# A change to a kernel

A Trainium2 kernel in raw Bass. Each change is traced through the code before it is run; then its result is given, and at the end why.

## The inputs

From the reference program:

~~~python
kernel_name = 'mk_audio_tower_d2_tok_audfeat768_r4_f1310f'
~~~

The reference program's inputs, by name, type and shape:

~~~text
x: float32 [16, 512, 192]
L0_tok_w_qkv: float32 [576, 192]
L0_tok_b_qkv: float32 [576]
L0_tok_w_proj: float32 [192, 192]
L0_tok_b_proj: float32 [192]
L0_attn_qkv_w: float32 [576, 192]
L0_attn_qkv_b: float32 [576]
L0_attn_qkv_B: float32 [576, 192]
L0_attn_proj_w: float32 [192, 192]
L0_attn_proj_b: float32 [192]
L0_attn_proj_B: float32 [192, 192]
L0_ffn_ln1_g: float32 [192]
L0_ffn_ln1_b: float32 [192]
L0_ffn_qkv_w: float32 [192, 576]
L0_ffn_proj_w: float32 [192, 192]
L0_ffn_proj_b: float32 [192]
L0_ffn_ln2_g: float32 [192]
L0_ffn_ln2_b: float32 [192]
L0_ffn_gate_w: float32 [192, 8]
L0_ffn_gate_b: float32 [8]
L0_ffn_w1: float32 [8, 192, 768]
L0_ffn_b1: float32 [8, 768]
L0_ffn_w2: float32 [8, 768, 192]
L0_ffn_b2: float32 [8, 192]
L1_attn_w_qkv: float32 [576, 192]
L1_attn_w_proj: float32 [192, 192]
L1_attn_b_proj: float32 [192]
L1_ffn_w1: float32 [768, 192]
L1_ffn_b1: float32 [768]
L1_ffn_w2: float32 [192, 768]
L1_ffn_b2: float32 [192]
~~~

## The kernel

This version passes the check below. Parts that the changes do not touch are left out, as marked.

~~~python
from contextlib import ExitStack
import numpy as np
import concourse.bass as bass
from concourse import mybir
from concourse.alu_op_type import AluOpType as ALU
ACT = mybir.ActivationFunctionType
F32 = mybir.dt.float32
BF16 = mybir.dt.bfloat16
I32 = mybir.dt.int32
U32 = mybir.dt.uint32
X = mybir.AxisListType.X
P = 128
B = 16
N_IN = 512
C = 192
HEADS = 12
HD = C // HEADS
# ... lines 18 to 20 left out
HC = C // 2
GROUPS = 3
EXPERTS = 8
HIDDEN = 768
HT = HIDDEN // P
T = B * P
TG = 512
NG = T // TG
LN_EPS = 1e-5
SCALE = float(HD) ** -0.5
OT_REG = 0.1
SINKHORN_ITERS = 10
DIAG_VAL = 1000.0
Q_EPS = 1e-8
ROUND = 12582912.0
STREAMS = 2
# ... lines 37 to 44 stand in the diff
    "vhi": [("at", "ff", "l1")],
    "probs": [("tok1", "at", "ff", "l1")],
    **{k: [("tok", "at", "ff", "l1")] for k in ("pv", "rec", "on", "oturned", "onT", "proj")},
    **{k: [("at", "ff", "l1")] for k in ("biased", "h")},
}
LAYOUT = [
    ("tok_w", HC, 2 * 3 * C), ("tok_b", P, 3 * C), ("tok_pw", HC, 2 * C), ("tok_pb", P, C),
    ("at_w", HC, 2 * 3 * C), ("at_b", P, 3 * C), ("at_pw", HC, 2 * C), ("at_pb", P, C),
    ("ff_w", HC, 2 * 3 * C), ("ff_pw", HC, 2 * C), ("ff_pb", P, C), ("ln1_g", HC, 2), ("ln1_b", HC, 2),
    ("ln2_g", HC, 2), ("ln2_b", HC, 2), ("gate_w", HC, 2 * EXPERTS), ("gate_b", P, EXPERTS),
    ("b1", P, EXPERTS * HT), ("b2", EXPERTS, C),
    ("l1_w", HC, 2 * 3 * C), ("l1_pw", HC, 2 * C), ("l1_pb", P, C),
    ("q_b1", P, HT), ("q_b2", P, C), ("q_w1", P, HT * C), ("q_w2", HC, 2 * HIDDEN),
]
OFFSET = {}
# ... lines 60 to 64 left out
def build(nc, x, packed, w1, w2, out):
    with ExitStack() as ctx:
# ... lines 67 to 76 left out
        def after(name, n):
            return sem(name), n + B * shared(name)[1]
        def sem(name):
            name = shared(name)[0]
            if name not in sems:
                sems[name] = ctx.enter_context(nc.semaphore(name))
            return sems[name]
        ps = [ctx.enter_context(nc.psum_tensor(f"ps{s}", [P, 4, 512], F32)) for s in range(STREAMS)]
        consts = sb("consts", [P, PACKED])
        def const(name):
            at, rows, cols = OFFSET[name]
            return consts[0:rows, at:at + cols]
        def chunks(name):
            return const(name).rearrange("p (c n) -> p c n", c=2)
        ident = sb("ident", [P, P])
# ... lines 92 to 97 left out
        hs = sb("hs", [P, B, C])
        featT = sb("featT", [HC, 2, T])
        logits = sb("logits", [P, B, EXPERTS])
        cw = sb("cw", [P, B, EXPERTS])
# ... lines 102 to 109 left out
        small = sb("small", [P, 96])
        allstats = sb("allstats", [P, B, 6])
        meanvar = sb("meanvar", [P, B, 2])
        rstd = sb("rstd", [P, B])
        newton = sb("newton", [P, B])
        varp = sb("varp", [P, B])
        x3 = sb("x3", [P, B, C])
# ... lines 117 to 122 left out
        gw = sb("gw", [P, B, 4])
# ... lines 124 to 127 left out
        bufs = []
# ... lines 129 to 172 left out
        def loaded(eng):
# ... lines 174 to 176 left out
            eng.wait_ge(sem("pads_ready"), 2 * STREAMS + 1)
        block = ctx.enter_context(nc.Block())
        def dve_stats(dve, part, s, n, keep):
            b = bufs[s]
            nc.vector.bn_stats(b.stats[:, 0:6], b.t1).then_inc(sem(f"{part}_stats"), 1)
            nc.vector.tensor_copy(keep, b.t1).then_inc(sem(f"{part}_kept"), 1)
# ... lines 183 to 194 left out
        def dve_normalize(dve, pre, s, n, src, dst):
            nc.vector.tensor_scalar(dst, src, meanvar[:, bass.ds(n - 1, 1), 0:1].rearrange("p o c -> p (o c)"),
                                    rstd[:, bass.ds(n - 1, 1)], ALU.subtract, ALU.mult).then_inc(
                                        sem(f"{pre}_xn"), 1)
        def pe_turn(pe, wait, done, s, n, src, bank):
            pe.wait_ge(*after(wait, n))
            for c in range(2):
                last = nc.tensor.transpose(ps[s][0:HC, bank, c * P:(c + 1) * P],
                                           src[:, c * HC:(c + 1) * HC], ident[:, :])
            last.then_inc(sem(done), 1)
        def act_turned(act, wait, done, s, n, dst, bank, gain=None, bias=None):
            act.wait_ge(*after(wait, n))
            if gain is None:
                nc.scalar.activation(dst, ps[s][0:HC, bank, 0:2 * P].rearrange("p (c n) -> p c n", c=2),
                                     ACT.Copy).then_inc(sem(done), 1)
                return
            for c in range(2):
                last = nc.scalar.activation(dst[:, c, :], ps[s][0:HC, bank, c * P:(c + 1) * P], ACT.Identity,
                                            bias=bias[:, c:c + 1], scale=gain[:, c:c + 1])
            last.then_inc(sem(done), 1)
        def at_pe_qkv(pe, pre, s, n, w):
            pe.wait_ge(*after(f"{pre}_xT", n))
            xT = bufs[s].xT
# ... lines 218 to 251 left out
        def at_act_qk(act, pre, s, n):
# ... lines 253 to 257 left out
            nc.scalar.activation(b.qT, flat[:, 0:GROUPS * P].rearrange("p (g n) -> p g n", g=GROUPS),
                                 ACT.Copy).then_inc(sem(f"{pre}_qkT"), 1)
# ... lines 260 to 262 left out
        TOK_PV = 300
# ... lines 264 to 288 left out
        def act_exp(act, pre, s, n):
            act.wait_ge(*after(f"{pre}_shifted", n))
            nc.scalar.activation(bufs[s].p, bufs[s].p, ACT.Exp, scale=SCALE).then_inc(sem(f"{pre}_probs"), 1)
# ... lines 292 to 297 left out
        def act_probs(act, pre, s, n):
            act.wait_ge(*after(f"{pre}_pturned", n))
            nc.scalar.activation(bufs[s].pT[:, 0:8 * P],
                                 ps[s][:, 0:2, :].rearrange("p b n -> p (b n)"),
                                 ACT.Copy).then_inc(sem(f"{pre}_pT_a"), 1)
# ... lines 303 to 305 left out
        def at_act_probs(act, pre, s, n):
            act.wait_ge(*after(f"{pre}_pturned", n))
            nc.scalar.activation(bufs[s].pT_hi, ps[s][:, 0:3, :].rearrange("p b n -> p (b n)"),
                                 ACT.Copy).then_inc(sem(f"{pre}_pT_hi"), 1)
        def at_dve_probs(dve, pre, s, n):
            dve.wait_ge(*after(f"{pre}_pT_hi", n))
            nc.vector.tensor_tensor(bufs[s].pT_lo, ps[s][:, 0:3, :].rearrange("p b n -> p (b n)"),
                                    bufs[s].pT_hi, ALU.subtract).then_inc(sem(f"{pre}_pT_lo"), 1)
# ... lines 314 to 324 left out
        def dve_softmax_norm(dve, pre, s, n, at=0):
# ... lines 326 to 348 left out
        def sinkhorn_stages(eng, stage):
            stage(None, None, (0, 1))
            stage(None, (0, 1), (1, 2))
            with eng.Fori(0, B - 3, 2) as i:
# ... lines 353 to 356 left out
        def both(step, n0, *args):
            for s in range(STREAMS):
                step(s, n0 + s, *args)
        @block.sync
        def _(sp):
            sp.dma_start(consts[:, :], packed[:, :]).then_inc(sem("consts_loaded"), 16)
            for s in range(STREAMS):
                sp.dma_start(bufs[s].xT, x[s]).then_inc(sem(f"tok_x{s}"), 16)
            with sp.Fori(0, B - 2 * STREAMS + 1, STREAMS) as i:
                for s in range(STREAMS):
                    sp.wait_ge(sem("tok_v"), i + s + 1)
                    sp.dma_start(bufs[s].xT, x[bass.ds(i + s + STREAMS, 1), :, :, :].rearrange(
# ... lines 369 to 372 left out
            with sp.Fori(0, EXPERTS - 3, 2) as e:
                for k in range(2):
                    sp.wait_ge(sem("moe_w_lo"), e + k + 1)
                    sp.dma_start(ew1[k], w1[bass.ds(e + k + 2, 1), :, :, :].rearrange(
                        "o p c n -> (o p) c n")).then_inc(sem(f"moe_w1_{k}"), 16)
                    sp.dma_start(ew2[k], w2[bass.ds(e + k + 2, 1), :, :, :].rearrange(
                        "o p c n -> (o p) c n")).then_inc(sem(f"moe_w2_{k}"), 16)
            sp.wait_ge(sem("result"), 1)
            for w in range(WINDOWS):
                sp.dma_start(out.rearrange("b (q w) c -> w q b c", w=WINDOWS)[w],
                             hs[w * WQ:(w + 1) * WQ, :, :]).then_inc(sem("stored"), 16)
            sp.wait_ge(sem("stored"), 16 * WINDOWS)
        flat_arena = arena[:, :, :].rearrange("p s n -> p (s n)")
# ... lines 386 to 391 stand in the diff
        W_SET = 2 * HIDDEN + HT * C
        w_at = 3 * HT * TG
        w1_parts = [[bf(w_at + k * W_SET + part * HIDDEN, HIDDEN)[0:HC, :].rearrange("p (c n) -> p c n", c=2)
                     for part in range(2)] for k in range(2)]
        w2_parts = [[bf(w_at + k * W_SET + 2 * HIDDEN + part * HT * C // 2, HT * C // 2).rearrange(
            "p (m n) -> p m n", m=HT) for part in range(2)] for k in range(2)]
        assert w_at + 2 * W_SET <= STREAMS * ARENA
        feat_hi, feat_lo = (featT[:, :, :].rearrange("p c n -> p (c n)").bitcast(BF16)[
            :, part * 2 * T:(part + 1) * 2 * T].rearrange("p (c n) -> p c n", c=2) for part in range(2))
        q_at = HT * T
        wq1T = bf(q_at, HT * P)[0:HC, :].rearrange("p (c n) -> p c n", c=2)
        wq2T = bf(q_at + HT * P, HT * C // 2).rearrange("p (m n) -> p m n", m=HT)
        q_end = q_at + HT * P + HT * C // 2
        w1_s = flat_arena[:, q_end:q_end + HT * C].rearrange("p (m n) -> p m n", m=HT)
        w1_q = bf(q_end + HT * C, HT * C // 2).rearrange("p (m n) -> p m n", m=HT)
        w2_q = bf(q_end + HT * C + HT * C // 2, HIDDEN)[0:HC, :].rearrange("p (c n) -> p c n", c=2)
        q_end2 = q_end + HT * C + HT * C // 2 + HIDDEN
        csb = flat_arena[0:HC, q_end2:q_end2 + 2 * P].rearrange("p (c n) -> p c n", c=2)
        sw2b = flat_arena[0:HC, q_end2 + 2 * P:q_end2 + 4 * P].rearrange("p (c n) -> p c n", c=2)
        assert q_end2 + 4 * P <= STREAMS * ARENA
        oq = flat_arena[:, q_end:q_end + B * C].rearrange("p (b n) -> p b n", b=B)
        wmax = flat_arena[:, q_end2 + 4 * P:q_end2 + 4 * P + C]
        assert q_end2 + 4 * P + C <= STREAMS * ARENA
        @block.gpsimd
        def _(pool):
            nc.gpsimd.memset(ident[:, :], 0.0).then_inc(sem("mask_zero"), 1)
# ... lines 418 to 428 left out
            for m, fill in ((ident, 1.0), (identb, 1.0), (diag_one, float(np.exp(SCALE) - 1.0))):
                nc.gpsimd.affine_select(out=m[:, :], in_=m[:, :], compare_op=ALU.not_equal, fill=fill, base=0,
                                        pattern=[[-1, P]], channel_multiplier=1).then_inc(sem("masks_ready"), 1)
            nc.gpsimd.affine_select(out=diag_off[:, :, :], in_=diag_off[:, :, :], compare_op=ALU.not_equal,
                                    fill=-DIAG_VAL, base=0, pattern=[[0, GROUPS], [-1, P]],
# ... lines 434 to 439 stand in the diff
                pe.wait_ge(sem("moe_gelu"), e * (NG * HT) + k * NG * HT + q + 1)
                for c in range(2):
                    for w, x in ((0, feat_hi), (0, feat_lo), (1, feat_hi)):
                        last = nc.tensor.matmul(ps[0][:, q % 4, :], w1_parts[k][w][:, c, m * P:(m + 1) * P],
                                                x[:, c, g * TG:(g + 1) * TG], start=(c == 0 and w == 0 and x is feat_hi),
                                                stop=(c == 1 and w == 1))
                last.then_inc(sem("moe_hidden"), 1)
        def moe_down(pe, e, k, g):
            pe.wait_ge(sem("moe_he_lo"), e * (NG * HT) + k * NG * HT + (g + 1) * HT + HT)
            for t in range(4):
                pe.wait_ge(sem("moe_added"), e * B + k * B + g * 4 + t + 1)
                for m in range(HT):
                    for h, w in ((he_hi, 0), (he_hi, 1), (he_lo, 0)):
                        last = nc.tensor.matmul(ps[1][:, t, 0:C], h[g % 2][:, m, t * P:(t + 1) * P],
                                                w2_parts[k][w][:, m, :], start=(m == 0 and w == 0 and h is he_hi),
                                                stop=(m == HT - 1 and h is he_lo))
                last.then_inc(sem("moe_out"), 1)
        def experts(eng, expert):
            with eng.Fori(0, EXPERTS - 3, 2) as e:
                expert(e, 0, True)
                expert(e, 1, True)
            expert(EXPERTS - 2, 0, True)
            expert(EXPERTS - 2, 1, False)
        @block.tensor
        def _(pe):
            loaded(pe)
            tok_w, tok_pw = chunks("tok_w"), chunks("tok_pw")
# ... lines 467 to 469 left out
            def tok_product(s, n, part):
                xT = bufs[s].xT
# ... lines 472 to 479 left out
            def tok_q(s, n):
                pe.wait_ge(sem(f"tok_x{s}"), (n - (1 + s)) * (16 // STREAMS) + 16)
                tok_product(s, n, 0)
            def tok_k(s, n):
                if not isinstance(n, int):
                    pe.wait_ge(*after("tok_h", n - STREAMS))
# ... lines 486 to 494 left out
            def tok_turn_k(s, n):
                pe.wait_ge(*after("tok_vpad", n))
                b = bufs[s]
                for g in range(GROUPS):
                    for t in range(STRIDE):
                        at = (1 + t) * HEADS + 4 * g
# ... lines 501 to 522 left out
            def tok_pv(s, n, half):
# ... lines 524 to 527 left out
                for l in range(6):
                    h = 4 * (l % GROUPS) + 2 * half + l // GROUPS
                    at = TOK_PV + h * (HD + 1)
# ... lines 531 to 542 left out
            def tok_pair(old, new):
# ... lines 544 to 547 left out
                if new is not None:
                    both(tok_q, new)
                both(lambda s, n: pe_turn(pe, "tok_on", "tok_oturned", s, n, bufs[s].on, 3), old)
                both(lambda s, n: pe_project(pe, "tok", s, n, tok_pw), old)
                if new is not None:
# ... lines 553 to 556 left out
            for pre, w, pw in (("at", chunks("at_w"), chunks("at_pw")), ("ff", chunks("ff_w"), chunks("ff_pw"))):
                def at_head(n):
                    both(lambda s, n: pe_turn(pe, f"{pre}_xn", f"{pre}_xturned", s, n, bufs[s].xn, 0), n)
                    both(lambda s, n: at_pe_qkv(pe, pre, s, n, w), n)
                    both(lambda s, n: at_pe_turn_qk(pe, pre, s, n), n)
                def at_pair(old, new):
# ... lines 563 to 565 left out
                    if new is not None:
                        both(lambda s, n: pe_turn(pe, f"{pre}_xn", f"{pre}_xturned", s, n, bufs[s].xn, 0), new)
                    both(lambda s, n: pe_turn(pe, f"{pre}_on", f"{pre}_oturned", s, n, bufs[s].on, 3), old)
                    for s in range(STREAMS):
                        if new is not None:
                            at_pe_qkv(pe, pre, s, new + s, w)
                        pe_project(pe, pre, s, old + s, pw)
# ... lines 573 to 599 stand in the diff
                for g in range(NG):
                    moe_up(pe, e, k, g)
                    if g > 0:
                        moe_down(pe, e, k, g - 1)
                moe_down(pe, e, k, NG - 1)
            experts(pe, expert)
            l1_w, l1_pw = chunks("l1_w"), chunks("l1_pw")
            def l1_qv(s, n, part, c):
                if part == 0 and c == 0:
                    pe.wait_ge(*after("l1_xT", n))
                last = nc.tensor.matmul(ps[s][:, 2 - part, part * C:(part + 1) * C], bufs[s].xT[:, c, 0:P],
# ... lines 611 to 614 left out
            def l1_turn_q(s, n):
                pe.wait_ge(*after("l1_pad", n))
                for g in range(GROUPS):
                    last = nc.tensor.transpose(ps[s][:, 0, g * P:(g + 1) * P],
                                               bufs[s].qk_pad[:, 4 * g:4 * g + 4, :], ident[:, :])
# ... lines 620 to 654 left out
            def l1_turn_max(s, n):
                pe.wait_ge(*after("l1_rowmax", n))
                nc.tensor.transpose(ps[s][0:HEADS, 3, 0:P], bufs[s].stats12, ident[:, :]).then_inc(
# ... lines 658 to 686 left out
            def l1_stage(post, half, pre):
                for it in range(2 * SINKHORN_ITERS):
# ... lines 689 to 692 left out
                    if post:
# ... lines 694 to 705 left out
                        if it == 13:
                            pe_turn(pe, "l1_on", "l1_oturned", *post, bufs[post[0]].on, 3)
                        if it in (14, 15):
                            l1_project(*post, it - 14)
                    if pre:
                        if it == 4:
                            pe_turn(pe, "l1_xn", "l1_xturned", *pre, bufs[pre[0]].xn, 2)
# ... lines 713 to 731 left out
                        if it == 18:
                            l1_gram(*pre, 3, 2)
                            if post:
                                pe.wait_ge(*after("l1_biased", post[1]))
                            l1_gram(*pre, 1, 0)
                        if it == 19:
# ... lines 738 to 747 stand in the diff
            pe.wait_ge(sem("q_cs_rows"), 1)
            for c in range(2):
                last = nc.tensor.matmul(p0[:, 0, c * HC:(c + 1) * HC], csb[:, c, :], ident[0:HC, 0:HC],
                                        start=True, stop=True)
            last.then_inc(sem("q_csrow"), 1)
            pe.wait_ge(sem("q_range"), 1)
            nc.tensor.transpose(p0[0:2, 1, 0:HC], small[0:HC, 20:22], ident[0:HC, 0:HC]).then_inc(
                sem("q_rangeturned"), 1)
            pe.wait_ge(sem("q_rangediag"), 1)
            nc.tensor.matmul(p0[:, 2, 0:2], ones[0:2, :], small[0:2, 24:26], start=True,
# ... lines 758 to 760 left out
            for c in range(2):
                for m in range(HT):
                    nc.tensor.transpose(tb[0:HC, c, m * P:(m + 1) * P], w1_q[:, m, c * HC:(c + 1) * HC],
                                        identb[:, :])
            for c in range(2):
                for m in range(HT):
                    last = nc.tensor.transpose(tb[:, 2 + m // 3, (m % 3) * C + c * HC:(m % 3) * C + (c + 1) * HC],
                                               w2_q[:, c, m * P:(m + 1) * P], identb[0:HC, 0:HC])
            last.then_inc(sem("q_wturned"), 1)
            for c in range(2):
                last = nc.tensor.matmul(p0[:, 3, c * HC:(c + 1) * HC], sw2b[:, c, :], ident[0:HC, 0:HC],
# ... lines 772 to 787 left out
            nc.tensor.transpose(p0[0:1, 0, 0:P], small[:, 30:31], ident[:, :]).then_inc(sem("q_hmaxturned"), 1)
# ... lines 789 to 803 left out
            nc.tensor.transpose(p0[0:2, 1, 0:P], small[:, 40:42], ident[:, :]).then_inc(sem("q_orangeturned"), 1)
            pe.wait_ge(sem("q_orangediag"), 1)
            nc.tensor.matmul(p0[:, 2, 0:2], ones[0:2, :], small[0:2, 76:78], start=True,
                             stop=True).then_inc(sem("q_orangespread"), 1)
        @block.scalar
        def _(act):
            loaded(act)
            def tok_kT(s, n):
                act.wait_ge(*after("tok_turned", n))
                nc.scalar.activation(bufs[s].kT.rearrange("p g t n -> p (g t n)"),
                                     ps[s][:, 0:3, :].rearrange("p b n -> p (b n)"),
                                     ACT.Copy).then_inc(sem("tok_kT"), 1)
            def tok_head(n):
                both(tok_kT, n)
            def tok_pair(old, new):
# ... lines 819 to 821 left out
                both(lambda s, n: act_turned(act, "tok_oturned", "tok_onT", s, n, bufs[s].onT, 3), old)
                if new is not None:
                    both(tok_kT, new)
            pairs(act, tok_head, tok_pair)
            for pre in ("at", "ff"):
                gain, bias = (const("ln1_g"), const("ln1_b")) if pre == "ff" else (None, None)
                def at_xT(s, n):
                    act_turned(act, f"{pre}_xturned", f"{pre}_xT", s, n, bufs[s].xT[:, :, 0:P], 0, gain, bias)
# ... lines 830 to 832 left out
                def at_pair(old, new):
                    both(lambda s, n: act_exp(act, pre, s, n), old)
                    both(lambda s, n: at_act_probs(act, pre, s, n), old)
                    if new is not None:
                        both(at_xT, new)
                    both(lambda s, n: act_turned(act, f"{pre}_oturned", f"{pre}_onT", s, n, bufs[s].onT, 3), old)
# ... lines 839 to 870 stand in the diff
                act.wait_ge(sem("moe_b1"), e + k + 1)
                for g in range(NG):
                    act.wait_ge(sem("moe_out"), e * B + k * B + g * 4 + 4)
                    for m in range(HT):
                        at = g * HT + m + 1
                        act.wait_ge(sem("moe_hidden"), e * (NG * HT) + k * NG * HT + at)
                        bias = b1cur[:, k, m:m + 1]
                        nc.scalar.activation(he_hi[g % 2][:, m, :], ps[0][:, (at - 1) % 4, :], ACT.Gelu, bias=bias)
                        act.wait_ge(sem("moe_he_lo"), e * (NG * HT) + k * NG * HT + at)
                        nc.scalar.activation(he[:, m, :], ps[0][:, (at - 1) % 4, :], ACT.Gelu,
                                             bias=bias).then_inc(sem("moe_gelu"), 1)
# ... lines 882 to 884 left out
            def qT(s, n):
                act.wait_ge(*after("l1_qturned", n))
                nc.scalar.activation(bufs[s].qT, ps[s][:, 0, 0:GROUPS * P].rearrange(
                    "p (g n) -> p g n", g=GROUPS), ACT.Copy).then_inc(sem("l1_qT"), 1)
            def kernel_exp(s, n, k):
# ... lines 890 to 892 left out
                for dst in (b.hi, b.p):
                    last = nc.scalar.activation(dst[:, j * GROUPS * P:(j + 1) * GROUPS * P],
                                                ps[s][:, j, 0:GROUPS * P], ACT.Exp,
                                                scale=1.0 / OT_REG, bias=neg_reg[:, 0:1])
                last.then_inc(sem("l1_kernel"), 1)
            def uT(s, n):
                act.wait_ge(*after("l1_uturned", n))
                nc.scalar.activation(bufs[s].uT_parts, ps[s][0:3 * HEADS, 3, 0:P // 2].bitcast(BF16),
                                     ACT.Copy).then_inc(sem("l1_uT"), 1)
            def probs(s, n):
                act.wait_ge(*after("l1_z", n))
                nc.scalar.activation(bufs[s].hi, bufs[s].pT, ACT.Exp).then_inc(sem("l1_probs_hi"), 1)
                act.wait_ge(*after("l1_probs_hi", n))
                nc.scalar.activation(bufs[s].pT, bufs[s].pT, ACT.Exp).then_inc(sem("l1_probs"), 1)
            def l1_stage(post, half, pre):
                if post:
                    uT(*post)
                if pre:
                    act_turned(act, "l1_xturned", "l1_xT", *pre, bufs[pre[0]].xT[:, :, 0:P], 2)
                if post:
                    probs(*post)
                    act_turned(act, "l1_oturned", "l1_onT", *post, bufs[post[0]].onT, 3)
                if pre:
                    qT(*pre)
# ... lines 917 to 930 stand in the diff
                    k = g * HT + m
                    act.wait_ge(sem("q_up"), k + 1)
                    nc.scalar.activation(gelu_out[:, m, g * TG:(g + 1) * TG], ps[k % 8 // 4][:, k % 4, :],
                                         ACT.Gelu, bias=const("q_b1")[:, m:m + 1],
                                         scale=small[:, 48 + m:49 + m]).then_inc(sem("q_gelu"), 1)
        @block.vector
        def _(dve):
            for s in range(STREAMS):
# ... lines 939 to 947 left out
            def row(n, src=None):
                return (hs if src is None else src)[:, bass.ds(n - 1, 1), :].rearrange("p o c -> p (o c)")
            def residual(pre, s, n, h, bias, bank=2):
                dve.wait_ge(*after(f"{pre}_proj", n))
                nc.vector.tensor_tensor(bufs[s].t1, ps[s][:, bank, 0:C], bias, ALU.add).then_inc(sem(f"{pre}_biased"), 1)
                dve.wait_ge(*after(f"{pre}_biased", n))
                nc.vector.tensor_tensor(bufs[s].t1, h, bufs[s].t1, ALU.add).then_inc(sem(f"{pre}_h"), 1)
            tok_b = const("tok_b")
            def tok_pool(s, n):
                dve.wait_ge(*after("tok_q", n))
                q4 = ps[s][:, 0:2, :].rearrange("p b n -> p (b n)").rearrange("p (t n) -> p n t", t=STRIDE)
                nc.vector.tensor_reduce(bufs[s].xn, q4[:, 0:C, :], X, ALU.max).then_inc(sem("tok_pooled"), 1)
            def tok_qk_pad(s, n):
                b = bufs[s]
                dve.wait_ge(*after("tok_pooled", n))
                nc.vector.tensor_tensor(b.qk_pad[:, 0:HEADS, 0:HD], b.xn.rearrange("p (h d) -> p h d", d=HD),
                                        tok_b[:, 0:C].rearrange("p (h d) -> p h d", d=HD), ALU.add)
# ... lines 965 to 989 left out
            def tok_out(s, n):
                dve.wait_ge(*after("tok_proj", n))
                nc.vector.tensor_tensor(bufs[s].t1, ps[s][:, 2, 0:C], const("tok_pb"), ALU.add).then_inc(
# ... lines 993 to 1022 left out
            def at_pairs(pre, src, qkv_bias, finish):
                def take_x(s, n):
                    dve_normalize(dve, pre, s, n, row(n, src), bufs[s].xn)
# ... lines 1026 to 1028 left out
                def pair(old, new):
                    both(lambda s, n: dve_softmax_shift(dve, f"{pre}_scores", pre, s, n, score_view(s),
                                                        4, GROUPS, P), old)
                    if new is not None:
# ... lines 1033 to 1035 left out
                    for s in range(STREAMS):
                        finish(s, old + s)
                        if new is not None:
                            at_dve_qkv(dve, pre, s, new + s, qkv_bias)
                pairs(dve, head, pair)
            def at_out(s, n):
                residual("at", s, n, row(n), const("at_pb"))
                dve.wait_ge(*after("at_h", n))
                dve_stats(dve, "n1", s, n, row(n))
            at_pairs("at", hs, const("at_b"), at_out)
            rstd_all("n1")
            for t in range(B):
                nc.vector.tensor_scalar(x3[:, t, :], hs[:, t, :], meanvar[:, t, 0:1], rstd[:, t:t + 1],
                                        ALU.subtract, ALU.mult).then_inc(sem("ff_x3"), 1)
            for t in range(B):
                dve.wait_ge(sem("ff_x3"), t + 1)
                nc.vector.bn_stats(allstats[:, t, :], x3[:, t, :]).then_inc(sem("n2_mv"), 1)
            rstd_all("n2")
            def ff_out(s, n):
                residual("ff", s, n, row(n, x3), const("ff_pb"))
                dve.wait_ge(*after("ff_h", n))
                dve_stats(dve, "n3", s, n, row(n, x3))
# ... lines 1058 to 1078 stand in the diff
            link(ins)
            for t in range(B):
                ins = nc.vector.max_index(idx8[:, t, :], top8[:, t, :], logits[:, t, :])
            link(ins)
            link(nc.vector.tensor_copy(gidx[:, :, :], idx8[:, :, 0:2]))
            link(nc.vector.tensor_tensor(gw[:, :, 0:1], top8[:, :, 1:2], top8[:, :, 0:1], ALU.subtract))
            nc.vector.tensor_copy(gw[:, :, 3:4], gw[:, :, 0:1]).then_inc(sem("moe_gap"), 1)
            dve.wait_ge(sem("moe_gapexp"), 1)
            link(nc.vector.tensor_scalar(gw[:, :, 2:3], gw[:, :, 1:2], 1.0, None, ALU.add))
            link(nc.vector.reciprocal(gw[:, :, 2:3], gw[:, :, 2:3]))
            link(nc.vector.tensor_tensor(gw[:, :, 1:2], gw[:, :, 1:2], gw[:, :, 2:3], ALU.mult))
            ia = iota8[:, :].unsqueeze(1).to_broadcast([P, B, EXPERTS])
            link(nc.vector.tensor_tensor(cw[:, :, :], ia, gidx[:, :, 0:1].to_broadcast([P, B, EXPERTS]), ALU.is_equal))
            link(nc.vector.tensor_tensor(logits[:, :, :], ia, gidx[:, :, 1:2].to_broadcast([P, B, EXPERTS]),
                                         ALU.is_equal))
            link(nc.vector.tensor_tensor(cw[:, :, :], cw[:, :, :], gw[:, :, 2:3].to_broadcast([P, B, EXPERTS]),
                                         ALU.mult))
            link(nc.vector.tensor_tensor(logits[:, :, :], logits[:, :, :],
# ... lines 1097 to 1125 stand in the diff
                    nc.vector.scalar_tensor_tensor(
                        out=hs[:, t, :], in0=ps[1][:, t % 4, 0:C], scalar=cwcur[:, k, t:t + 1],
                        in1=hs[:, t, :], op0=ALU.mult, op1=ALU.add).then_inc(sem("moe_added"), 1)
            def expert(e, k, more):
                nc.vector.tensor_copy(cwcur[:, k, :].unsqueeze(2), cw[:, :, bass.ds(e + k, 1)]).then_inc(
                    sem("moe_cwcur"), 1)
                dve.wait_ge(sem("moe_cwcur"), e + k + 1)
                for g in range(NG):
                    for m in range(HT):
                        dve.wait_ge(sem("moe_gelu"), e * (NG * HT) + k * NG * HT + g * HT + m + 1 + 4)
                        nc.vector.tensor_tensor(he_lo[g % 2][:, m, :], he[:, m, :], he_hi[g % 2][:, m, :],
                                                ALU.subtract).then_inc(sem("moe_he_lo"), 1)
# ... lines 1138 to 1143 left out
            dve.wait_ge(sem("moe_added"), EXPERTS * B + 4)
            for s in range(STREAMS):
                nc.vector.memset(bufs[s].qk_pad, 0.0)
                nc.vector.memset(bufs[s].v_ext[:, 0:HEADS, :], 1.0)
            for t in range(B):
                nc.vector.bn_stats(allstats[:, t, :], hs[:, t, :]).then_inc(sem("n4_mv"), 1)
            rstd_all("n4")
            def q_squares(s, n):
# ... lines 1152 to 1158 left out
                nc.vector.tensor_reduce(b.n2, q2.rearrange("p (h d) -> p h d", d=HD), X,
                                        ALU.add).then_inc(sem("l1_norm2"), 1)
# ... lines 1161 to 1167 left out
            def q_unit(s, n):
# ... lines 1169 to 1172 left out
                nc.vector.tensor_scalar(length, length, Q_EPS, None, ALU.add).then_inc(sem("l1_norm"), 1)
# ... lines 1174 to 1196 left out
            def rescale(s, n, it):
# ... lines 1198 to 1200 left out
                nc.vector.tensor_reduce(b.n2, ps[s][:, 3, SUMS:SUMS + 2 * HEADS].rearrange(
                    "p (h k) -> p h k", k=2), X, ALU.add).then_inc(sem("l1_summed"), 1)
# ... lines 1203 to 1208 left out
                if it < 2 * SINKHORN_ITERS - 1:
                    nc.vector.tensor_tensor(b.x_parts[:, :, 1], x, b.x_parts[:, :, 0],
                                            ALU.subtract).then_inc(sem("l1_xlo"), 1)
            def split_u(s, n):
# ... lines 1213 to 1215 left out
                nc.vector.tensor_tensor(b.nt, b.rec, b.u_parts[:, 0:HEADS], ALU.subtract).then_inc(
# ... lines 1217 to 1220 left out
                nc.vector.tensor_tensor(b.u_parts[:, 2 * HEADS:3 * HEADS], b.nt, b.u_parts[:, HEADS:2 * HEADS],
                                        ALU.subtract).then_inc(sem("l1_uparts"), 1)
# ... lines 1223 to 1273 left out
            def l1_stage(post, half, pre):
                for it in range(2 * SINKHORN_ITERS):
                    if half:
                        rescale(*half, it)
                    if post:
# ... lines 1279 to 1292 left out
                        if it == 12:
                            dve_softmax_norm(dve, "l1", *post)
                        if it == 15:
                            l1_out(*post)
                    if pre:
                        if it == 3:
                            dve_normalize(dve, "l1", *pre, row(pre[1]), bufs[pre[0]].xn)
# ... lines 1300 to 1311 left out
                        if it == 17:
                            kernel_lo(*pre, 0)
                        if it == 18:
                            kernel_lo(*pre, 1)
                        if it == 19:
                            kernel_lo(*pre, 2)
# ... lines 1318 to 1327 stand in the diff
            rc2 = small[A96, 16:18]
            w1n = const("q_w1").rearrange("p (m n) -> p m n", m=HT)
            w2n = const("q_w2").rearrange("p (c n) -> p c n", c=2)
            def absmax(dst, src):
# ... lines 1332 to 1337 stand in the diff
            link(nc.vector.tensor_tensor(abs2, hi2, lo2, ALU.max))
            dve.wait_ge(sem("q_wmaxturned"), 1)
            link(nc.vector.tensor_reduce(wm2, ps[0][A96, 3, 0:2 * P].rearrange("p (c n) -> p c n", c=2), X, ALU.max))
            link(nc.vector.reciprocal(wm2, wm2))
            link(nc.vector.tensor_tensor(wm2, abs2, wm2, ALU.mult))
            for step in rsqrt_steps(abs2, wm2, pw2):
# ... lines 1344 to 1348 left out
            link(nc.vector.tensor_scalar(up2, up2, 1.0, None, ALU.add))
# ... lines 1350 to 1356 left out
            nc.vector.tensor_tensor(small[A96, 20:21], hi2[:, 0:1], hi2[:, 1:2], ALU.max)
            nc.vector.tensor_tensor(small[A96, 21:22], lo2[:, 0:1], lo2[:, 1:2], ALU.max).then_inc(
                sem("q_range"), 1)
            def quant_range(pre, rows, at):
                dve.wait_ge(sem(f"{pre}turned"), 1)
                link(nc.vector.tensor_reduce(small[0:2, at:at + 1], ps[0][0:2, 1, 0:rows], X, ALU.max))
                link(nc.vector.tensor_scalar(small[0:2, at:at + 1], small[0:2, at:at + 1], 0.0, None, ALU.max))
                nc.vector.tensor_scalar(small[0:2, at + 1:at + 3], ident[0:2, 0:2], small[0:2, at:at + 1], None,
                                        ALU.mult).then_inc(sem(f"{pre}diag"), 1)
                dve.wait_ge(sem(f"{pre}spread"), 1)
                link(nc.vector.tensor_copy(small[:, at + 8:at + 10], ps[0][:, 2, 0:2]))
                sc, lo, hi, rs = (small[:, at + k:at + k + 1] for k in (4, 5, 6, 10))
                link(nc.vector.tensor_tensor(sc, small[:, at + 8:at + 9], small[:, at + 9:at + 10], ALU.add))
                link(nc.vector.tensor_scalar(sc, sc, 1.0 / 255.0, 1e-8, ALU.mult, ALU.max))
                link(nc.vector.reciprocal(rs, sc))
                link(nc.vector.tensor_scalar(lo, small[:, at + 9:at + 10], rs, ROUND, ALU.mult, ALU.add))
                link(nc.vector.tensor_scalar(lo, lo, ROUND, -1.0, ALU.subtract, ALU.mult))
# ... lines 1374 to 1401 left out
            nc.vector.tensor_scalar(small[:, 48:54], s1, sx, None, ALU.mult).then_inc(sem("q_hidden_scale"), 1)
# ... lines 1403 to 1414 left out
            nc.vector.tensor_reduce(small[:, 30:31], small[:, 64:64 + NG], X, ALU.max).then_inc(sem("q_hmax"), 1)
            dve.wait_ge(sem("q_hmaxturned"), 1)
            nc.vector.tensor_reduce(small[0:1, 31:32], ps[0][0:1, 0, 0:P], X, ALU.max).then_inc(sem("q_hmaxone"), 1)
# ... lines 1418 to 1423 left out
            for g in range(NG):
                part = gelu_out[:, :, g * TG:(g + 1) * TG]
                link(nc.vector.tensor_scalar(part, part, rsh, ROUND, ALU.mult, ALU.add))
                nc.vector.tensor_scalar(hqs[g], part, ROUND, 127.0, ALU.subtract, ALU.min).then_inc(sem("q_hq"), 1)
# ... lines 1428 to 1435 left out
            nc.vector.tensor_scalar(small[:, 41:42], small[:, 42:43], -1.0, None, ALU.mult).then_inc(
# ... lines 1437 to 1441 left out
            nc.vector.tensor_tensor(hs[:, :, :], hs[:, :, :], oq, ALU.add).then_inc(sem("result"), 1)
def kernel(**inputs):
# ... lines 1444 to 1448 left out
    def rows(v):
# ... lines 1450 to 1467 left out
    for name, (at, n, cols) in OFFSET.items():
# ... lines 1469 to 1480 left out
~~~

## The check

Each version is built for the chip and then run in the instruction-level simulator with its race detector on. The run must end, and the outputs must be finite and agree with the reference within bounds. A version can fail by a data race, a semaphore race, a deadlock, NaN or inf, wrong values, a read of memory that it has not written, or a refusal by the build. The simulator fills memory that was never written with NaN and refuses most reads of bytes that still belong to an earlier tile. The race detector takes semaphore waits and drains, with what follows from them, as order. Queue order serves between TensorE's matmuls and transposes, except in the row-tile case below; on another engine it does not order a compute instruction's write after an earlier compute instruction's read, whatever the distance. It also counts as data races, when nothing orders them, two engines on one PSUM bank and 32-partition quadrant, reads included; two matmuls from different row tiles of one tiling mode into one bank and quadrant; and two Pool instructions in which different Q7 cores both read or both write the same 16 partitions, the cores being counted from each operand's start partition. A wait on an engine's compute instruction covers its earlier compute instructions. Most reads of SBUF or PSUM bytes last written under another tensor's name are refused, padding included.

## Change 1, to the kernel above

~~~diff
--- before.py
+++ after.py
@@ -37,8 +37,7 @@
 SHARED = {
     **{k: [("n0", "n1", "n3", "n5")] for k in ("stats", "kept")},
     "mv": [("n0", "n1", "n2", "n3", "n4", "n5")],
-    **{k: [("at", "ff", "ff2", "l1", "q")] for k in ("xn", "xturned")},
-    "xT": [("at", "ff", "ff2", "l1")],
+    **{k: [("at", "ff", "l1")] for k in ("xn", "xturned", "xT")},
     **{k: [("at", "ff")] for k in ("qkv", "pad", "qkturned", "qkT")},
     **{k: [("tok1", "at", "ff")] for k in ("scores", "max", "shifted", "pturned")},
     **{k: [("at", "ff")] for k in ("pT_hi", "pT_lo")},
@@ -386,6 +385,8 @@
         gelu_out = flat_arena[:, 0:HT * T].rearrange("p (m n) -> p m n", m=HT)
         def bf(lo, words):
             return flat_arena[:, lo:lo + words].bitcast(BF16)
+        feat32 = flat_arena[0:HC, 0:2 * T].rearrange("p (c n) -> p c n", c=2)
+        cwT = flat_arena[0:EXPERTS, 2 * T:3 * T]
         he = flat_arena[:, 0:HT * TG].rearrange("p (m n) -> p m n", m=HT)
         he_hi, he_lo = ([bf(HT * TG * (1 + k) + part * HT * TG // 2, HT * TG // 2).rearrange(
             "p (m n) -> p m n", m=HT) for k in range(2)] for part in range(2))
@@ -434,6 +435,27 @@
                                     channel_multiplier=1).then_inc(sem("masks_ready"), 1)
             nc.gpsimd.iota(iota8[:, :], pattern=[[1, EXPERTS]], base=0, channel_multiplier=0,
                            allow_small_or_imprecise_dtypes=True).then_inc(sem("masks_ready"), 1)
+        def turned(t):
+            return ps[t // 8][0:HC, t % 8 // 2, (t % 2) * 2 * P:(t % 2 + 1) * 2 * P]
+        def pe_turn_all(pe, pre):
+            for t in range(B):
+                pe.wait_ge(sem(f"{pre}_xn"), t + 1)
+                for c in range(2):
+                    last = nc.tensor.transpose(turned(t)[:, c * P:(c + 1) * P], x3[:, t, c * HC:(c + 1) * HC],
+                                               ident[:, :])
+                last.then_inc(sem(f"{pre}_xturned"), 1)
+        def act_turned_all(act, pre, dst, gain=None, bias=None):
+            for t in range(0, B, 2):
+                act.wait_ge(sem(f"{pre}_xturned"), t + 2)
+                bank = ps[t // 8][0:HC, t % 8 // 2, :].rearrange("p (t c n) -> p c t n", t=2, c=2)
+                for c in range(2):
+                    to = dst[:, c, t * P:(t + 2) * P].rearrange("p (t n) -> p t n", t=2)
+                    if gain is None:
+                        last = nc.scalar.activation(to, bank[:, c], ACT.Copy)
+                    else:
+                        last = nc.scalar.activation(to, bank[:, c], ACT.Identity, bias=bias[:, c:c + 1],
+                                                    scale=gain[:, c:c + 1])
+                last.then_inc(sem(f"{pre}_feat"), 1)
         def moe_up(pe, e, k, g):
             for m in range(HT):
                 q = g * HT + m
@@ -573,27 +595,25 @@
                     if new is not None:
                         both(lambda s, n: at_pe_turn_qk(pe, pre, s, n), new)
                 pairs(pe, at_head, at_pair)
-            with pe.Fori(0, B - STREAMS + 1, STREAMS) as i:
-                both(lambda s, n: pe_turn(pe, "ff2_xn", "ff2_xturned", s, n, bufs[s].xn, 0), i + 1)
-                def gate(s, n):
-                    pe.wait_ge(*after("ff2_xT", n))
-                    for c in range(2):
-                        last = nc.tensor.matmul(ps[s][:, 1, 0:EXPERTS], bufs[s].xT[:, c, 0:P],
-                                                chunks("gate_w")[:, c, :], start=(c == 0), stop=(c == 1))
-                    last.then_inc(sem("ff_logits"), 1)
-                both(gate, i + 1)
+            pe_turn_all(pe, "gate")
+            pe.wait_ge(sem("gate_feat"), B // 2)
+            for t in range(B):
+                for c in range(2):
+                    last = nc.tensor.matmul(ps[0][:, 0, t * EXPERTS:(t + 1) * EXPERTS],
+                                            feat32[:, c, t * P:(t + 1) * P], chunks("gate_w")[:, c, :],
+                                            start=(c == 0), stop=(c == 1))
+            last.then_inc(sem("gate_logits"), 1)
             pe.wait_ge(sem("moe_cw"), 1)
-            with pe.Fori(0, B - STREAMS + 1, STREAMS) as i:
-                def turn_cw(s, n):
-                    pe.wait_ge(*after("moe_cw_copy", n))
-                    nc.tensor.transpose(ps[s][0:EXPERTS, 0, 0:P], bufs[s].xn[:, 0:EXPERTS],
-                                        ident[:, :]).then_inc(sem("moe_cwturned"), 1)
-                def bias2(s, n):
-                    pe.wait_ge(*after("moe_cwT", n))
-                    nc.tensor.matmul(ps[s][:, 1, 0:C], bufs[s].onT[0:EXPERTS, 0, :], const("b2"),
-                                     start=True, stop=True).then_inc(sem("moe_bias2"), 1)
-                both(turn_cw, i + 1)
-                both(bias2, i + 1)
+            for t in range(B):
+                last = nc.tensor.transpose(ps[1][0:EXPERTS, t // 4, (t % 4) * P:(t % 4 + 1) * P], cw[:, t, :],
+                                           ident[:, :])
+            last.then_inc(sem("moe_cwturned"), 1)
+            pe.wait_ge(sem("moe_cwT"), 1)
+            for t in range(B):
+                last = nc.tensor.matmul(ps[t // 8][:, t % 8 // 2, (t % 2) * C:(t % 2 + 1) * C],
+                                        cwT[:, t * P:(t + 1) * P], const("b2"), start=True, stop=True)
+                if t % 8 == 7:
+                    last.then_inc(sem("moe_bias2"), 1)
             pe.wait_ge(sem("moe_start"), 1)
             def expert(e, k, more):
                 pe.wait_ge(sem("moe_w_lo"), e + k + 1)
@@ -738,10 +758,10 @@
                             l1_gram(*pre, 1, 1)
                             l1_gram(*pre, 1, 2)
             sinkhorn_stages(pe, l1_stage)
-            with pe.Fori(0, B - STREAMS + 1, STREAMS) as i:
-                both(lambda s, n: pe_turn(pe, "q_xn", "q_xturned", s, n, bufs[s].xn, 0), i + 1)
+            pe_turn_all(pe, "q")
             p0 = ps[0]
             pe.wait_ge(sem("q_wmax"), 1)
+            pe.wait_ge(sem("q_feat"), B // 4)
             for c in range(2):
                 last = nc.tensor.transpose(p0[0:HC, 3, c * P:(c + 1) * P], wmax[:, c * HC:(c + 1) * HC], ident[:, :])
             last.then_inc(sem("q_wmaxturned"), 1)
@@ -839,32 +859,21 @@
                     if new is not None:
                         both(lambda s, n: at_act_qk(act, pre, s, n), new)
                 pairs(act, at_head, at_pair)
-            with act.Fori(0, B - STREAMS + 1, STREAMS) as i:
-                both(lambda s, n: act_turned(act, "ff2_xturned", "ff2_xT", s, n, bufs[s].xT[:, :, 0:P], 0,
-                                             const("ln2_g"), const("ln2_b")), i + 1)
-                def keep(s, n):
-                    act.wait_ge(*after("ff2_xT", n))
-                    for c in range(2):
-                        last = nc.scalar.activation(feat_hi[:, c, bass.ds((n - 1) * P, P)],
-                                                    bufs[s].xT[:, c, 0:P], ACT.Copy)
-                    last.then_inc(sem("ff_feat_hi"), 1)
-                both(keep, i + 1)
-                act.wait_ge(sem("ff_feat_lo"), i + STREAMS)
-            act.wait_ge(sem("moe_gap"), 1)
-            nc.scalar.activation(gw[:, :, 1:2], gw[:, :, 3:4], ACT.Exp).then_inc(sem("moe_gapexp"), 1)
-            with act.Fori(0, B - STREAMS + 1, STREAMS) as i:
-                def cwT(s, n):
-                    act.wait_ge(*after("moe_cwturned", n))
-                    nc.scalar.activation(bufs[s].onT[0:EXPERTS, 0, :], ps[s][0:EXPERTS, 0, 0:P],
-                                         ACT.Copy).then_inc(sem("moe_cwT"), 1)
-                both(cwT, i + 1)
-            act.wait_ge(sem("moe_start"), 1)
+            act_turned_all(act, "gate", feat32, const("ln2_g"), const("ln2_b"))
+            act.wait_ge(sem("gate_feat"), B // 2)
+            nc.scalar.activation(feat_hi, feat32, ACT.Copy).then_inc(sem("gate_feat_hi"), 1)
             def split_weights(k, n):
                 act.wait_ge(sem(f"moe_w1_{k}"), (n - (1 + k)) * 8 + 16)
                 act.wait_ge(sem(f"moe_w2_{k}"), (n - (1 + k)) * 8 + 16)
                 nc.scalar.activation(w1_parts[k][0], ew1[k], ACT.Copy)
                 nc.scalar.activation(w2_parts[k][0], ew2[k], ACT.Copy).then_inc(sem("moe_w_hi"), 1)
             split_weights(0, 1)
+            act.wait_ge(sem("moe_gap"), 1)
+            nc.scalar.activation(gw[:, :, 1:2], gw[:, :, 3:4], ACT.Exp).then_inc(sem("moe_gapexp"), 1)
+            act.wait_ge(sem("moe_cwturned"), 1)
+            nc.scalar.activation(cwT, ps[1][0:EXPERTS, :, :].rearrange("p b n -> p (b n)"),
+                                 ACT.Copy).then_inc(sem("moe_cwT"), 1)
+            act.wait_ge(sem("moe_start"), 1)
             def expert(e, k, more):
                 nc.scalar.activation(b1cur[:, k, :], const("b1")[:, bass.ds(e * HT + k * HT, HT)],
                                      ACT.Copy).then_inc(sem("moe_b1"), 1)
@@ -917,14 +926,7 @@
                     for k in range(4):
                         kernel_exp(*pre, k)
             sinkhorn_stages(act, l1_stage)
-            with act.Fori(0, B - STREAMS + 1, STREAMS) as i:
-                def keep(s, n):
-                    act.wait_ge(*after("q_xturned", n))
-                    for c in range(2):
-                        last = nc.scalar.activation(featT[:, c, bass.ds((i + s) * P, P)],
-                                                    ps[s][0:HC, 0, c * P:(c + 1) * P], ACT.Copy)
-                    last.then_inc(sem("q_featT"), 1)
-                both(keep, i + 1)
+            act_turned_all(act, "q", featT)
             act.wait_ge(sem("q_hidden_scale"), 1)
             for g in range(NG):
                 for m in range(HT):
@@ -1058,21 +1060,16 @@
                 nc.vector.tensor_tensor(row(n), row(n), bufs[s].t1, ALU.add).then_inc(sem("ff_sum"), 1)
             at_pairs("ff", x3, None, ff_out)
             rstd_all("n3")
-            with dve.Fori(0, B - STREAMS + 1, STREAMS) as i:
-                both(lambda s, n: dve_normalize(dve, "ff2", s, n, row(n, x3), bufs[s].xn), i + 1)
-                def feat_rest(s, n):
-                    dve.wait_ge(sem("ff_feat_hi"), n)
-                    last = nc.vector.tensor_tensor(feat_lo[:, :, bass.ds((n - 1) * P, P)], bufs[s].xT[:, :, 0:P],
-                                                   feat_hi[:, :, bass.ds((n - 1) * P, P)], ALU.subtract)
-                    last.then_inc(sem("ff_feat_lo"), 1)
-                both(feat_rest, i + 1)
-                def take_logits(s, n):
-                    dve.wait_ge(*after("ff_logits", n))
-                    nc.vector.tensor_tensor(logits[:, bass.ds(i + s, 1), :].rearrange("p o c -> p (o c)"),
-                                            ps[s][:, 1, 0:EXPERTS], const("gate_b"), ALU.add).then_inc(
-                                                sem("ff_logits_kept"), 1)
-                both(take_logits, i + 1)
-            dve.wait_ge(sem("ff_logits_kept"), B)
+            def normalize_all(pre, src):
+                for t in range(B):
+                    nc.vector.tensor_scalar(x3[:, t, :], src[:, t, :], meanvar[:, t, 0:1], rstd[:, t:t + 1],
+                                            ALU.subtract, ALU.mult).then_inc(sem(f"{pre}_xn"), 1)
+            normalize_all("gate", x3)
+            dve.wait_ge(sem("gate_logits"), 1)
+            nc.vector.tensor_tensor(logits[:, :, :], ps[0][:, 0, 0:B * EXPERTS].rearrange("p (b e) -> p b e", b=B),
+                                    const("gate_b").unsqueeze(1).to_broadcast([P, B, EXPERTS]), ALU.add).then_inc(
+                                        sem("gate_logits_kept"), 1)
+            dve.wait_ge(sem("gate_logits_kept"), 1)
             dve.wait_ge(sem("ff_sum"), B)
             for t in range(B):
                 ins = nc.vector.max(top8[:, t, :], logits[:, t, :])
@@ -1097,29 +1094,25 @@
                                          gw[:, :, 1:2].to_broadcast([P, B, EXPERTS]), ALU.mult))
             nc.vector.tensor_tensor(cw[:, :, :], cw[:, :, :], logits[:, :, :], ALU.add).then_inc(sem("moe_cw"), 1)
             dve.wait_ge(sem("moe_cw"), 1)
-            with dve.Fori(0, B - STREAMS + 1, STREAMS) as i:
-                def cw_copy(s, n):
-                    nc.vector.tensor_copy(bufs[s].xn[:, 0:EXPERTS],
-                                          cw[:, bass.ds(i + s, 1), :].rearrange("p o c -> p (o c)")).then_inc(
-                                              sem("moe_cw_copy"), 1)
-                both(cw_copy, i + 1)
-                def add_bias2(s, n):
-                    dve.wait_ge(*after("moe_bias2", n))
-                    nc.vector.tensor_tensor(row(n), row(n), ps[s][:, 1, 0:C], ALU.add).then_inc(
-                        sem("moe_b2_added"), 1)
-                both(add_bias2, i + 1)
-            dve.wait_ge(sem("moe_b2_added"), B)
-            nc.vector.memset(small[:, 0:1], 0.0).then_inc(sem("moe_gelu"), 4)
-            nc.vector.memset(small[:, 1:2], 0.0).then_inc(sem("moe_added"), 4)
-            nc.vector.memset(small[:, 2:3], 0.0).then_inc(sem("moe_out"), 8)
-            nc.vector.memset(small[:, 4:5], 0.0).then_inc(sem("moe_he_lo"), HT)
-            nc.vector.memset(small[:, 3:4], 0.0).then_inc(sem("moe_start"), 1)
+            dve.wait_ge(sem("gate_feat_hi"), 1)
+            nc.vector.tensor_tensor(feat_lo, feat32, feat_hi, ALU.subtract).then_inc(sem("gate_feat_lo"), 1)
             def split_weights(k, n):
                 dve.wait_ge(sem("moe_w_hi"), n)
                 nc.vector.tensor_tensor(w1_parts[k][1], ew1[k], w1_parts[k][0], ALU.subtract)
                 nc.vector.tensor_tensor(w2_parts[k][1], ew2[k], w2_parts[k][0], ALU.subtract).then_inc(
                     sem("moe_w_lo"), 1)
             split_weights(0, 1)
+            for half in range(2):
+                dve.wait_ge(sem("moe_bias2"), half + 1)
+                rows = hs[:, half * 8:(half + 1) * 8, :].rearrange("p (b t) c -> p b (t c)", t=2)
+                nc.vector.tensor_tensor(rows, rows, ps[half][:, :, 0:2 * C], ALU.add).then_inc(
+                    sem("moe_b2_added"), 1)
+            dve.wait_ge(sem("moe_b2_added"), 2)
+            nc.vector.memset(small[:, 0:1], 0.0).then_inc(sem("moe_gelu"), 4)
+            nc.vector.memset(small[:, 1:2], 0.0).then_inc(sem("moe_added"), 4)
+            nc.vector.memset(small[:, 2:3], 0.0).then_inc(sem("moe_out"), 8)
+            nc.vector.memset(small[:, 4:5], 0.0).then_inc(sem("moe_he_lo"), HT)
+            nc.vector.memset(small[:, 3:4], 0.0).then_inc(sem("moe_start"), 1)
             def add_outputs(e, k, g):
                 for t in range(4 * g, 4 * g + 4):
                     dve.wait_ge(sem("moe_out"), e * B + k * B + t + 1 + 8)
@@ -1318,10 +1311,7 @@
                             kernel_lo(*pre, 3)
             sinkhorn_stages(dve, l1_stage)
             rstd_all("n5")
-            with dve.Fori(0, B - STREAMS + 1, STREAMS) as i:
-                both(lambda s, n: dve_normalize(dve, "q", s, n, row(n), bufs[s].xn), i + 1)
-                dve.wait_ge(sem("q_featT"), i + STREAMS)
-            dve.wait_ge(sem("q_featT"), B)
+            normalize_all("q", hs)
             A96 = slice(0, HC)
             hi2, lo2, abs2 = small[A96, 0:2], small[A96, 2:4], small[A96, 4:6]
             wm2, cs2, pw2, up2 = small[A96, 6:8], small[A96, 8:10], small[A96, 10:12], small[A96, 12:14]
@@ -1332,6 +1322,7 @@
                 return nc.vector.tensor_reduce(dst, src, X, ALU.max, apply_absolute_value=True)
             nc.vector.tensor_reduce(wmax, w1n.rearrange("p m n -> p n m"), X, ALU.max,
                                     apply_absolute_value=True).then_inc(sem("q_wmax"), 1)
+            dve.wait_ge(sem("q_feat"), B // 2)
             nc.vector.tensor_reduce(hi2, featT[:, :, :], X, ALU.max)
             link(nc.vector.tensor_reduce(lo2, featT[:, :, :], X, ALU.min))
             link(nc.vector.tensor_scalar(lo2, lo2, -1.0, None, ALU.mult))
~~~

### Trace

1. Hunks in order.
 - `SHARED`: drops ff2 and q from `xn` and `xturned`, and ff2 from `xT`.
 - Arena views: `feat32` at words 0..4095 (rows 0-95) and `cwT` at 4096..6143 (rows 0-7).
 - Helpers: `turned`, `pe_turn_all`, `act_turned_all`, on all eight banks of `ps[0]` and `ps[1]`.
 - PE: gate turn, 16 logits products, 16 cw transposes, 16 b2 products.
 - PE q: all turns, then a wait `q_feat` >= 4.
 - ACT: `feat32`, `feat_hi`, weight split moved ahead of `moe_gap`, one `cwT` copy, then q features into `featT`.
 - DVE: `normalize_all` into `x3`, one logits add, `feat_lo`, split moved ahead of the bias add and primers, two bias adds.
 - DVE q: normalize without interleaved waits, `wmax`, then wait `q_feat` >= 8.

2. Semaphore counts. With ff2 removed, l1 moves from place 3 to place 2 in the shared tuple, and `after` adds `B * place`; the 16 ff2 increments vanished with it, so l1 waits expect 32 + n. The names `gate_xn`, `q_xn` and so on have no tuple naming them. The lookup `shared` is left out, but such names as `ff_x3` already use `sem` on an unlisted name. Six names go (`ff_logits`, `ff_logits_kept`, `ff_feat_hi`, `ff_feat_lo`, `moe_cw_copy`, `q_featT`) and ten come: net four. The Trainium skill's overview gives 256 per core; the total in use cannot be formed from the printed lines.

3. Gate turn. DVE for t=0 writes `x3[:, 0, :]` in place, exact overlap, after `rstd_all("n3")`. PE waits t+1. t=0 uses bank 0 columns 0..255, t=1 columns 256..511, t=7 bank 3 of `ps[0]`, t=15 bank 3 of `ps[1]`. ACT for t=0 waits 2, so both writers of bank 0 are done before it reads; PE moves only to fresh banks. For t=14 it waits 16. The view `p (t c n) -> p c t n` with t=2, c=2, n=128 matches the column layout, and `bank[:, c]` is [96,2,128] like `to`. No bank meets two engines.

4. Are old readers of these banks and of the arena finished? `gate_xn` stands behind DVE's `ff_out` of every n, which waited for `ff_proj`. PE issued that product after the ACT `onT` copy. A wait on an engine's compute instruction covers its earlier compute instructions, so ACT, PE and DVE work of ff is all behind `gate_xn`, including the `ff_sum` read of `bufs[s].t1`. That also frees words 0..4095 for `feat32`.

5. Logits. `pe.wait_ge(sem("gate_feat"), B // 2)` is 8, and eight pair copies each increment once, so every bank has been read before bank 0 of `ps[0]` is rewritten. Sixteen groups of 8 columns share the bank. Each `start` clears the bank's written-bits, yet group t is closed by c=1 before t+1 begins, and the PSUM page says data stay. 128 columns fit. DVE waits for `gate_logits`, incremented by the last product; `gate_b` broadcast over 16 gives [P,16,8], with one PSUM input.

6. `feat_hi` and `feat_lo`. ACT waits `gate_feat` 8 on its own writes, then copies [96,2,2048]. DVE waits `gate_feat_hi` 1 before the subtract. PE's `moe_up` reads `feat_lo` only after `moe_start`, whose memset follows it on DVE. `he` (0..3071) and `he_hi` overwrite `feat32` and `cwT` later: ACT waits for `moe_start` first, which lies behind the DVE read, and behind PE's reads through `gate_logits` and `moe_bias2`.

7. cw turn. PE waits `moe_cw`; t=0..15 fill four 512-column banks of `ps[1]`, rows 0-7. ACT's old reads there closed with `gate_feat` 8. `cwT` copies all 2048 columns, every one written. PE waits `moe_cwT`, then writes t=0..7 in `ps[0]`, banks 0..3, columns 0..191 and 192..383, increment at t=7, then `ps[1]`, increment at t=15. DVE's logits read of `ps[0]` precedes `moe_cw`. DVE half 0 waits 1 and reads `ps[0]` while PE is in `ps[1]`; half 1 waits 2. `rows` is [P,4,384] against `ps[half][:, :, 0:384]`. t=9 is bank 0, columns 192..383, hs row 9: agrees.

8. Does moving the weight split early collide or hang? W parts begin at word 9216, above `cwT`'s end 6144. Former arena users there ended by step 4. ACT: `feat_hi`, DMA counts 16, split, then `moe_gap`. DVE incremented `moe_gap` without needing the split; it waits `moe_w_hi` only after `moe_cw`. PE needs `moe_cw`, ACT needs `moe_cwturned`, PE needs `moe_cwT`, DVE needs `moe_bias2`. The chain has no back edge provided the first weight DMAs do not wait on the later `moe_start`. Those lines, 370 to 372, are left out. The three lines have just room for the loop and two transfers.

9. Expert entry. All primers still precede the `moe_start` increment; `moe_b2_added` is waited at 2 with two increments. ACT and PE wait for `moe_start`, so the first `ps[0]` and `ps[1]` writes follow both DVE bias reads.

10. q phase. `x3` is rewritten by `normalize_all("q", hs)`; PE's gate reads closed through `gate_logits`. `featT` was last read by `moe_up`, far behind. PE waits `q_feat` 4: four pair copies are t=0,2,4,6, precisely all banks of `ps[0]`. Its next writes are to p0 banks 3, 0, 1 and 2, all in `ps[0]`. Is ACT perhaps still reading `ps[1]` when `tb` is written? The definition of `tb` is left out, but `q_rangediag` is waited first, and that follows DVE's `q_range`, after `q_feat` 8. Covered either way.

11. `wmax` now precedes any feature wait. Its arena words could be old l1 buffers: the last stage's `onT` copy precedes PE's projection, and DVE's `l1_out` follows it, then `rstd_all("n5")`. Hence ACT and PE are finished. `hi2` reads `featT` after `q_feat` 8.

12. Operands: `Copy` and `Identity` on ACT read PSUM fp32 legally; lhsT `cwT` slices and `const("b2")` both start at partition 0 with 8 rows. `cwT` and `feat32` are defined before the engine blocks that use them, and the old ACT-local `cwT` is gone.

13. No fault was found. The riskiest access is PE's reuse of `ps[0]` bank 3 in the q phase while ACT still works through `ps[1]`; `pe.wait_ge(sem("q_feat"), B // 4)` closes it by count. What remains open is the semaphore total. The forecast is a pass.

Verdict before the run: it passes the check (chance of passing: 84 in 100).

### Result

The version passed the check.

## Why change 1 passed

A near version failed with a data race:

~~~text
PsumBankConflict: PSUM bank conflict (core 0): PE WRITE(ps0) and the earlier Activation READ(ps0) both use PSUM bank 3, partitions 0-31, and nothing orders them: the earlier instruction is Activation instruction #963 and engine PE is only synchronized with Activation instructions through #955.
Prior Instruction I-7538 : ACT Activation out=[dt.float32@featT_set+2816:[[4096, 96], [1, 256]]] in=[dt.float32@ps0_set+1664:[[2048, 96], [256, 2], [1, 128]], 0, 1, 0] func=ActivationFunctionType.Copy  update:S[q_feat]++1
[cut]
~~~

From that version to this one:

~~~diff
--- before.py
+++ after.py
@@ -762,4 +762,5 @@
             p0 = ps[0]
             pe.wait_ge(sem("q_wmax"), 1)
+            pe.wait_ge(sem("q_feat"), B // 4)
             for c in range(2):
                 last = nc.tensor.transpose(p0[0:HC, 3, c * P:(c + 1) * P], wmax[:, c * HC:(c + 1) * HC], ident[:, :])
~~~

The weakest place is the start of the q tail on TensorE. Before the change, DVE reached `q_wmax` only after `dve.wait_ge(sem("q_featT"), B)`, so PE's `pe.wait_ge(sem("q_wmax"), 1)` also covered ACT's feature copies. Now the `wmax` reduction is issued ahead of `dve.wait_ge(sem("q_feat"), B // 2)`, so `q_wmax` says nothing about ACT's feature copies.

PE then transposes `wmax` into `p0[0:HC, 3, ...]`, bank 3 of `ps[0]`, which ACT reads for t=6 and 7. The added `pe.wait_ge(sem("q_feat"), B // 4)` waits for 4, met after the pairs t=0, 2, 4 and 6, which are all four banks of `ps[0]`.

The near version lacks only that line, and its message names the collision. ACT #963 reads `ps0_set+1664`, which is 3*512+128, and writes `featT_set+2816`, which is 2048+768: the c=1 copy of t=6, carrying `q_feat`. PE was synchronized with ACT only through #955. The message as printed gives no PE instruction id, but the PE writer can only be the `wmax` transpose: the turns of t=6 and 7 come before that read, and PE's later writes to this bank stand behind `q_rangediag`, which follows DVE's wait for `q_feat` 8.

The deciding rule, two engines on one bank and quadrant needing order, is in the message and in the Trainium skill's PSUM page.

The trace in hindsight. Step 10 decided it: it counted four pair copies against `B // 4` and found them to be all the banks of `ps[0]`. 

Step 8 leaned on the left-out lines 370 to 372 and guessed their content. Steps 4 and 11 took the arena's earlier users from code that is partly left out, and step 2 could not form the semaphore total. The pass settles for this build and simulator that these refuse nothing and neither hang nor race; it settles nothing about the chip.

To carry over. When a change moves a DVE increment ahead of the wait that used to cover another engine's PSUM reads, recheck each engine that relied on that increment, and count its new wait bank by bank.
